# A change to a kernel

A Trainium2 kernel in raw Bass. Each change is traced through the code before it is run; then its result is given, and at the end why.

## The inputs

From the reference program:

~~~python
kernel_name = 'mk_gnn_preln_d1_gnn_r32_7f1e64'
_drawn_inputs = setup_inputs
def setup_inputs(seed: int=0):
    np.random.seed(seed)
    _w = jnp.asarray
    def _rec_inputs():
        import jax
        import jax.numpy as jnp
        _gk = jax.random.key(seed)
        x = -0.0003929 + 0.9999 * jax.random.normal(jax.random.fold_in(_gk, 1), (512, 1024), jnp.float32)
        _s = jax.random.randint(jax.random.fold_in(_gk, 2), (4096,), 0, 512, jnp.int32)
        _d = jax.random.randint(jax.random.fold_in(_gk, 3), (4096,), 0, 512, jnp.int32)
        _loop = jnp.arange(512, dtype=jnp.int32)
        src = jnp.concatenate([_s, _d, _loop])
        dst = jnp.concatenate([_d, _s, _loop])
        _o = jnp.argsort(dst, stable=True)
        src = src[_o]
        dst = dst[_o]
        return (x, src, dst)
    x, src, dst = _rec_inputs()
    def _L0_gnn_setup():
        import jax, jax.numpy as jnp
        import numpy as np
        NH, NO = (128, 384)
        N = NH + NO
        E_HH, E_OO, E_HO = (256, 1280, 512)
        E = E_HH + E_OO + E_HO
        D = 1024
        key = jax.random.key(seed)
        ks = jax.random.split(key, 12)
        w = lambda k, s: jax.random.normal(k, s, jnp.float32) * 0.02
        return {'n_f': jax.random.normal(ks[0], (N, D), jnp.float32), 'W_hh': w(ks[1], (2 * D, D)), 'b_hh': jnp.zeros((D,), jnp.float32), 'W_oo': w(ks[2], (2 * D, D)), 'b_oo': jnp.zeros((D,), jnp.float32), 'W_ho': w(ks[3], (2 * D, D)), 'b_ho': jnp.zeros((D,), jnp.float32), 'W_a': w(ks[4], (D, 1)), 'b_a': jnp.zeros((1,), jnp.float32), 'W_hn': w(ks[5], (2 * D, D)), 'b_hn': jnp.zeros((D,), jnp.float32), 'W_on': w(ks[6], (2 * D, D)), 'b_on': jnp.zeros((D,), jnp.float32), 'edge_src': jax.random.randint(ks[7], (E,), 0, N, jnp.int32), 'edge_dst': jax.random.randint(ks[8], (E,), 0, N, jnp.int32)}
    _L0_gnn_all = _L0_gnn_setup()
    _L0_gnn_in = {k: v for k, v in _L0_gnn_all.items() if k in ('W_hh', 'b_hh', 'W_oo', 'b_oo', 'W_ho', 'b_ho', 'W_a', 'b_a', 'W_hn', 'b_hn', 'W_on', 'b_on')}
    del _L0_gnn_all
    return {'x': x, 'src': src, 'dst': dst, 'L0_gnn_W_hh': _L0_gnn_in['W_hh'], 'L0_gnn_b_hh': _L0_gnn_in['b_hh'], 'L0_gnn_W_oo': _L0_gnn_in['W_oo'], 'L0_gnn_b_oo': _L0_gnn_in['b_oo'], 'L0_gnn_W_ho': _L0_gnn_in['W_ho'], 'L0_gnn_b_ho': _L0_gnn_in['b_ho'], 'L0_gnn_W_a': _L0_gnn_in['W_a'], 'L0_gnn_b_a': _L0_gnn_in['b_a'], 'L0_gnn_W_hn': _L0_gnn_in['W_hn'], 'L0_gnn_b_hn': _L0_gnn_in['b_hn'], 'L0_gnn_W_on': _L0_gnn_in['W_on'], 'L0_gnn_b_on': _L0_gnn_in['b_on']}
def setup_inputs(seed=0):
    import zlib
    import numpy as np
    out = dict(_drawn_inputs(seed))
    spreads = {'L0_gnn_b_hh': (0.0, 2.0),
     'L0_gnn_b_oo': (0.0, 2.0),
     'L0_gnn_b_ho': (0.0, 0.8),
     'L0_gnn_b_hn': (0.0, 0.1),
     'L0_gnn_b_on': (0.0, 0.1)}
    factors = {'L0_gnn_W_hh': 8.0, 'L0_gnn_W_oo': 8.0, 'L0_gnn_W_ho': 6.667, 'L0_gnn_W_a': 6.285}
    for name, (base, spread) in spreads.items():
        noise = np.random.default_rng([zlib.crc32(name.encode()), seed]).standard_normal(out[name].shape)
        drawn = base * np.exp(spread * noise) if base else spread * noise
        out[name] = jnp.asarray(drawn.astype(out[name].dtype))
    for name, factor in factors.items():
        out[name] = (out[name] * factor).astype(out[name].dtype)
    return out
~~~

## The kernel

This version passes the check below. Parts that the changes do not touch are left out, as marked.

~~~python
import concourse.bass as bass
from concourse import mybir
from contextlib import ExitStack
P = 128
N, D = 512, 1024
NB = N // P
KT = D // P
HALF = 512
NHALF = D // HALF
E_HH, E_OO = 256, 1280
E_HO = 8704 - E_HH - E_OO
T_HH, T_OO, T_HO = E_HH // P, E_OO // P, E_HO // P
T_ALL = T_HO + T_OO + T_HH
T_NODE = T_HO + T_OO
KC = 4
GROUPS = (0, T_HO // 4, T_HO // 2, T_NODE // 2, T_ALL // 2)
PH_HO, PH_OO, PH_HH, PH_TOP, PH_G = 0, 8, 16, 24, 32
CHUNKS = 40
RAW = 4
SPLIT = 2
TILES_COUNT = 10
TILES_OO = [3] * 8
TILES_HH = [2, 1, 1, 1, 2, 1, 1, 1]
TILES_TOP = [2, 1, 1, 1, 2, 1, 1, 1]
TILES_G = [2, 2, 2, 0, 0, 0, 0]
PEAK_HH, PEAK_HO = 3, 4
ORDER = (1, 2, 3, 0)
SLOTS = 4
RUN = T_HO // SLOTS
OO_RUNS = (0, 3, 6, 8)
HH_AT = 58
UNCHANGED = 1024.0
PACK = 4096
EMPTY = -3.0e38
TINY = 1.0e-30
EPS = 1e-5
def column(n):
    if n < T_HO:
        return RUN * (n % SLOTS) + n // SLOTS
    n -= T_HO
    return T_HO + OO_RUNS[n % SLOTS] + n // SLOTS
def build(nc, x, src, dst, w_chunks, biases, w_a, b_a, out):
    f32, f32r, bf16, f16 = mybir.dt.float32, mybir.dt.float32r, mybir.dt.bfloat16, mybir.dt.float16
    i32, i16 = mybir.dt.int32, mybir.dt.int16
    ALU = mybir.AluOpType
    ACT = mybir.ActivationFunctionType
    AX = mybir.AxisListType
    def dram(name, shape):
        return nc.dram_tensor(name, shape, f32, kind="Internal").ap()
# ... lines 50 to 53 left out
    with ExitStack() as ctx:
        def sb(name, shape, dt):
            return ctx.enter_context(nc.sbuf_tensor(name, shape, dt))
        def shared(*specs):
            got = []
            for spec in specs[:-1]:
                with nc.sbuf_tensor(*spec) as t:
                    got.append(t)
            return got + [sb(*specs[-1])]
        def sem(name):
            return ctx.enter_context(nc.semaphore(name))
        h_t = sb("h_t", [P, 2, KT, N], f32r)
        g_raw, raw = shared(("g_raw", [P, RAW, KC, HALF], f32r), ("raw", [P, RAW, KC, HALF], f32))
        x_again, w_hi = shared(("x_again", [P, NHALF, NB, HALF], f32), ("w_hi", [P, SPLIT, KC, HALF], f32r))
        w_lo = sb("w_lo", [P, SPLIT, KC, HALF], f32r)
        gath = sb("gath", [P, 2, SLOTS, D], f32)
        feat_hi, partial = shared(("feat_hi", [P, 2 * KT, E_HH], f32r), ("partial", [P, NB, D], f32))
        feat_lo, g_on_left, hh_rows, h_sb = shared(("feat_lo", [P, 2 * KT, E_HH], f32r),
                                                   ("g_on_left", [P, 2, NB, HALF], f32r),
                                                   ("hh_rows", [P, 2 * T_HH, D], f32), ("h_sb", [P, NB, D], f32))
        count_buf, att_t, stage = shared(("count_buf", [P, 2, NB, 2, N], bf16), ("att_t", [P, 2, NB, N], f32r),
# ... lines 75 to 85 left out
                   (h_t[:, 0, 0:NB], h_t[:, 0, NB:2 * NB])]
        att_hi, att_lo = att_t[:, 1], att_t[:, 0]
        wa = sb("wa", [P, D], f32)
        ba = sb("ba", [P, 1], f32)
        ident = sb("ident", [P, P], f32)
        warm = sb("warm", [P, 1], f32)
        zeros = sb("zeros", [P, P], f16)
        node_row = sb("node_row", [P, N], f16)
        i_src = sb("i_src", [P, T_ALL], i32)
        i_dst = sb("i_dst", [P, T_ALL], i32)
        f_src = sb("f_src", [P, T_ALL], f32)
        step_at = sb("step_at", [P, T_ALL], f32)
        f_dst = sb("f_dst", [P, T_ALL], f32)
# ... lines 99 to 116 left out
        bank = [ctx.enter_context(nc.psum_tensor(f"bank{i}", [P, HALF], f32)) for i in range(8)]
# ... lines 118 to 124 left out
        s_raw = [sem(f"raw_landed{i}") for i in range(RAW)]
        s_whi, s_wlo, s_wused = sem("weights_hi"), sem("weights_lo"), sem("weights_used")
# ... lines 127 to 132 left out
        s_esum, s_logit, s_scat = sem("edge_summed"), sem("logit_ready"), sem("logits_scattered")
# ... lines 134 to 145 left out
        def blocks(t):
            return t.rearrange("(b p) d -> p b d", p=P)
        @block.sync
        def _(sp):
            for b in range(NB):
                sp.dma_start(x_sb[:, b], x[b * P:(b + 1) * P, :]).then_inc(s_x[b], 16)
            for c in range(2):
                sp.dma_start(raw[:, c], w_chunks[c]).then_inc(s_raw[c], 16)
            for t0, tiles, e0 in ((0, T_HO, E_HH + E_OO), (T_HO, T_OO, E_HH), (T_NODE, T_HH, 0)):
                for to, of in ((i_src, src), (i_dst, dst)):
                    sp.dma_start(to[:, t0:t0 + tiles], of[e0:e0 + tiles * P].rearrange("(p t) -> p t", p=P)
                                  ).then_inc(s_idx, 16)
            for c in range(2, RAW):
                sp.dma_start(raw[:, c], w_chunks[c]).then_inc(s_raw[c], 16)
            sp.dma_start(wa[:, :], w_a.to_broadcast((P, D))).then_inc(s_const, 16)
            sp.dma_start(ba[:, :], b_a.to_broadcast((P, 1))).then_inc(s_const, 16)
            for n in range(2):
                sp.dma_start(bias[:, n], biases[n:n + 1, :].to_broadcast((P, D))).then_inc(s_bias, 16)
            sp.wait_ge(s_h, NB)
            sp.dma_start(blocks(h_dram), h_sb[:, :, :]).then_inc(s_hd, 16)
            sp.wait_ge(s_empty, 1)
            for t in pair_tab.values():
                sp.dma_start(t.rearrange("(p n) o -> p (n o)", p=P), stage[:, 0].rearrange("p b n -> p (b n)")
                              ).then_inc(s_tabs, 16)
            with sp.Fori(1, CHUNKS // RAW) as i:
                for s in range(RAW):
                    sp.wait_ge(s_wlo, 2 * RAW * i + 2 * (s + 1 - RAW))
                    sp.dma_start(raw[:, s], w_chunks[bass.ds(RAW * i + s, 1)].rearrange("o p k n -> (o p) k n")
                                 ).then_inc(s_raw[s], 16)
            for n in range(NB * NHALF):
                b, half = ORDER[n // NHALF], n % NHALF
                sp.wait_ge(s_out, n + 1)
                sp.dma_start(out[b * P:(b + 1) * P, half * HALF:(half + 1) * HALF],
                             partial[:, b, half * HALF:(half + 1) * HALF]).then_inc(s_stored, 16)
            sp.wait_ge(s_stored, 16 * NB * NHALF)
        @block.scalar
        def _(act):
            act.wait_ge(s_warm, 1)
            nc.scalar.activation(warm[:, :], warm[:, :], ACT.Sqrt)
            def std(b):
                act.wait_ge(s_var, b + 1)
                nc.scalar.activation(rstd[:, 1, b:b + 1], rstd[:, 0, b:b + 1], ACT.Sqrt).then_inc(s_std, 1)
            for b in range(NB):
# ... lines 189 to 192 left out
                nc.scalar.activation(h_sb[:, b], x_sb[:, b], ACT.Relu, bias=rstd[:, 3, b:b + 1],
                                     scale=rstd[:, 2, b:b + 1]).then_inc(s_h, 1)
            def split_hi(c, parts=(0, 1)):
                act.wait_ge(s_raw[c % RAW], 16 * (c // RAW + 1))
                if c >= SPLIT:
                    act.wait_ge(s_wused, c - SPLIT + 1)
                for n in parts:
                    k = slice(n * KC // 2, (n + 1) * KC // 2)
                    nc.scalar.activation(w_hi[:, c % SPLIT, k], raw[:, c % RAW, k], ACT.Copy).then_inc(s_whi, 1)
            def transposed_hi(first):
                for k in range(first, first + KT // 2):
                    act.wait_ge(s_tr, k + 1)
                    nc.scalar.activation(h_t[:, 0, k], bank[k][:, :], ACT.Copy).then_inc(s_thi, 1)
            split_hi(0, (0,))
            transposed_hi(0)
# ... lines 208 to 210 left out
            def store_half(tab, half, side):
                act.dma_start(blocks(tab)[:, :, half * HALF:(half + 1) * HALF], stage[:, side]
                              ).then_inc((s_pst, s_qst)[side], 16)
            def store_p(n, kind):
                act.wait_ge(s_pev, n + 2)
                store_half(node_tab[kind][0], n % 2, 0)
            def evacuate_q(n, kind):
                act.wait_ge(s_wused, 4 * (n + 1))
                if n:
                    act.wait_ge(s_qst, 16 * n)
                else:
                    act.wait_ge(s_tabs, 48)
                for b in range(NB):
                    i = nc.scalar.activation(stage[:, 1, b], bank[4 + b][:, :], ACT.Copy)
                i.then_inc(s_qev, 1)
                act.wait_ge(s_qev, n + 2)
                store_half(node_tab[kind][1], n % 2, 1)
# ... lines 228 to 238 left out
            def src_steps(g):
                if g >= 2:
                    act.wait_ge(s_oused, g - 1)
                for j in range(2):
                    t = 2 * g + j
                    i = nc.scalar.activation(row_src[:, g % 2, j], node_row[:, :], ACT.Sign, bias=step_at[:, t:t + 1])
                i.then_inc(s_steps, 1)
            def evacuate_sums(n):
                act.wait_ge(s_oused, GROUPS[n + 1])
                if n >= 2:
                    act.wait_ge(s_diff, 1)
                for b in range(2):
                    i = nc.scalar.activation(step_sums[:, n % 2, b], bank[2 * n + b][:, :], ACT.Copy)
                i.then_inc(s_cev, 1)
            def feature_hi(first):
                for k in range(first, first + KT // 2):
                    act.wait_ge(s_tr, KT + k + 1)
                    nc.scalar.activation(feat_hi[:, 2 * k:2 * k + 2].rearrange("p k e -> p (k e)"), bank[k][:, :],
                                         ACT.Copy).then_inc(s_thi, 1)
# ... lines 258 to 260 left out
            src_steps(0)
            src_steps(1)
            evacuate_q(1, "ho")
            feature_hi(0)
            feature_hi(KT // 2)
            split_hi(9)
            for g in range(2, GROUPS[1]):
                src_steps(g)
            act.wait_ge(s_qst, 32)
            evacuate_sums(0)
            for g in range(GROUPS[1], GROUPS[4]):
                src_steps(g)
                if g == GROUPS[2] + 1:
                    evacuate_sums(1)
            evacuate_sums(2)
            evacuate_sums(3)
            for n in (2, 3):
                split_hi(4 * n + 2)
                split_hi(4 * n + 3)
                store_p(n, "oo")
                split_hi(4 * n + 4)
                evacuate_q(n, "oo")
                split_hi(4 * n + 5)
            for c in range(18, 28):
                split_hi(c)
            act.wait_ge(s_hhlog, 1)
            for n in range(2):
                act.dma_start(bias[:, n], biases[3 + n:4 + n, :].to_broadcast((P, D))).then_inc(s_bias, 16)
            for c in range(28, 36):
                split_hi(c)
            def g_hi(q):
                act.wait_ge(s_wused, PH_G + 2 * q + 2)
                if q == 1:
                    act.wait_ge(s_part, 2)
                if q == 2:
                    act.wait_ge(s_wlo, 2 * (CHUNKS - 2))
                for b in range(NB):
                    i = nc.scalar.activation(g_split[q][0][:, b], bank[4 * (q % 2) + b][:, :], ACT.Copy)
                i.then_inc(s_ghi, 1)
            def exps(kind, ready, bias_at, order=range(NB)):
                act.wait_ge(s_peak, ready)
                for b in order:
                    nc.scalar.activation(tab_sb[kind][:, b], tab_sb[kind][:, b], ACT.Exp,
                                         bias=peak[:, bias_at, b:b + 1]).then_inc(s_exp, 1)
# ... lines 305 to 316 left out
            exps(1, 2, 5, ORDER)
            act.wait_ge(s_wused, CHUNKS)
            for half in range(NHALF):
                act.dma_start(x_again[:, half], blocks(x)[:, :, half * HALF:(half + 1) * HALF]).then_inc(s_xre, 16)
            for n, b in enumerate(ORDER):
                act.wait_ge(s_attr, n + 1)
                nc.scalar.activation(att_hi[:, b], bank[b][:, :], ACT.Copy).then_inc(s_athi, 1)
        @block.vector
        def _(dve):
            steps = [0]
            def step(i):
                steps[0] += 1
                i.then_inc(s_dve, 1)
                dve.wait_ge(s_dve, steps[0])
            def variance(b):
                dve.wait_ge(s_x[b], 16)
                for j in range(2):
                    i = nc.vector.bn_stats(stats[:, b, j], x_sb[:, b, j * HALF:(j + 1) * HALF])
                step(i)
                step(nc.vector.bn_aggr(mv[:, b], stats[:, b]))
                nc.vector.tensor_scalar(rstd[:, 0, b:b + 1], mv[:, b, 1:2], EPS, None, ALU.add).then_inc(s_var, 1)
            for b in range(0, NB, 2):
                pair = slice(b, b + 2)
# ... lines 340 to 346 left out
                step(nc.vector.tensor_scalar(half, half, -0.5, 1.5, ALU.mult, ALU.add))
                step(nc.vector.tensor_tensor(r, r, half, ALU.mult))
                nc.vector.scalar_tensor_tensor(out=rstd[:, 3, pair], in0=mv[:, pair, 0], scalar=-1.0, in1=r,
                                               op0=ALU.mult, op1=ALU.mult).then_inc(s_norm, 1)
            def split_lo(c, parts=(0, 1)):
                for n in parts:
                    k = slice(n * KC // 2, (n + 1) * KC // 2)
                    dve.wait_ge(s_whi, 2 * c + (n + 1))
                    nc.vector.tensor_tensor(w_lo[:, c % SPLIT, k], raw[:, c % RAW, k],
                                            w_hi[:, c % SPLIT, k].bitcast(f32), ALU.subtract).then_inc(s_wlo, 1)
            def transposed_lo(first):
                for k in range(first, first + KT // 2):
                    dve.wait_ge(s_thi, k + 1)
                    nc.vector.tensor_tensor(h_t[:, 1, k], bank[k][:, :], h_t[:, 0, k].bitcast(f32), ALU.subtract
                                            ).then_inc(s_tlo, 1)
            split_lo(0, (0,))
# ... lines 363 to 372 left out
            step(nc.vector.tensor_scalar(dst_block[:, 1], dst_block[:, 0], 1, None, ALU.bitwise_and))
            nc.vector.tensor_scalar(dst_at[:, 1], dst_block[:, 1], float(PACK - 1), 1.0, ALU.mult, ALU.add)
            step(nc.vector.tensor_tensor(dst_at[:, 0], dst_block[:, 0], dst_block[:, 1], ALU.add))
            step(nc.vector.tensor_scalar(dst_at[:, 0], dst_at[:, 0], -0.5 * P, None, ALU.mult))
            nc.vector.tensor_tensor(dst_at[:, 0], dst_at[:, 0], f_dst[:, :], ALU.add)
            step(nc.vector.tensor_tensor(same[:, 1:T_NODE], f_dst[:, 1:T_NODE], f_dst[:, 0:T_NODE - 1], ALU.is_equal))
            for first in (*range(0, T_HO, RUN), *(T_HO + at for at in OO_RUNS)):
                i = nc.vector.memset(same[:, first:first + 1], 0.0)
            step(i)
            nc.vector.scalar_tensor_tensor(out=q_index[:, :], in0=same[:, :], scalar=UNCHANGED, in1=f_dst[:, 0:T_NODE],
                                           op0=ALU.mult, op1=ALU.add)
            nc.vector.scalar_tensor_tensor(out=cell[:, :], in0=f_dst[:, 0:T_NODE], scalar=float(N),
                                           in1=f_src[:, 0:T_NODE], op0=ALU.mult, op1=ALU.add)
            nc.vector.scalar_tensor_tensor(out=pair_hh[:, :], in0=f_dst[:, T_NODE:T_ALL], scalar=float(N),
                                           in1=f_src[:, T_NODE:T_ALL], op0=ALU.mult, op1=ALU.add).then_inc(s_index, 1)
            def evacuate_p(n, half, slot):
                dve.wait_ge(s_wused, 4 * n + 2)
                for b in range(NB):
                    i = nc.vector.tensor_tensor(stage[:, 0, b], bank[b][:, :], bias[:, slot, bass.ds(half * HALF, HALF)],
                                                ALU.add)
                i.then_inc(s_pev, 1)
            def edges(n):
                slot, at = n % SLOTS, column(n)
                dve.wait_ge(s_prow[slot], 16 * (n // SLOTS) + 16)
                dve.wait_ge(s_qrow[slot], 16 * (n // SLOTS) + 16)
                p, q = edge_p[:, slot], edge_q[:, slot]
                nc.vector.tensor_tensor(p, p, q, ALU.add).then_inc(s_esum, 1)
                dve.wait_ge(s_esum, n + 1)
                nc.vector.scalar_tensor_tensor(out=p, in0=p, scalar=0.0, in1=wa[:, :], op0=ALU.max, op1=ALU.mult,
                                               accum_out=logit[:, at:at + 1]).then_inc(s_logit, 1)
            split_lo(2)
            split_lo(3)
            dve.wait_ge(s_bias, 32)
# ... lines 406 to 415 left out
            dve.wait_ge(s_pst, 32)
            def feature_lo(first):
                for k in range(first, first + KT // 2):
                    dve.wait_ge(s_thi, KT + k + 1)
                    hi, lo = (t[:, 2 * k:2 * k + 2].rearrange("p k e -> p (k e)") for t in (feat_hi, feat_lo))
                    dve.wait_ge(s_tr, 2 * KT)
                    nc.vector.tensor_tensor(lo, bank[k][:, :], hi.bitcast(f32), ALU.subtract).then_inc(s_tlo, 1)
            def one_hot(g):
                if g >= 2:
                    dve.wait_ge(s_oused, g - 1)
                for j in range(2):
                    t = 2 * g + j
                    i = nc.vector.tensor_scalar(row_dst[:, g % 2, j], node_row[:, 0:2 * P], dst_at[:, 0, t:t + 1],
                                                dst_at[:, 1, t:t + 1], ALU.is_equal, ALU.mult)
                i.then_inc(s_one, 1)
            one_hot(0)
            one_hot(1)
            def difference(to, n):
                dve.wait_ge(s_cev, n + 1)
                sums = step_sums[:, n % 2]
                nc.vector.tensor_tensor(to[:, :, 1:N], sums[:, :, 1:N], sums[:, :, 0:N - 1], ALU.subtract)
                for b in range(2):
                    i = nc.vector.tensor_tensor(to[:, b, 0:1], sums[:, b, 0:1], sums[:, b, N - 1:N], ALU.add)
                step(i)
            def upper(to, of):
                return nc.vector.tensor_scalar(to, of, 13, None, ALU.logical_shift_right)
            def lower(to, of):
                of = of.rearrange("p b n -> p (b n)").bitcast(i16).rearrange("p (b n h) -> p b n h", b=2, h=2)[:, :, :, 0]
                return nc.vector.tensor_scalar(of if to is None else to, of, 2 * PACK - 1, None, ALU.bitwise_and)
            def halves(of):
                return of.rearrange("p b n -> p (b n)").bitcast(i16).rearrange("p (b n h) -> p b n h", b=2, h=2)[:, :, :, 0]
            def double(to, of):
                return nc.vector.tensor_scalar(to, of, 2.0, None, ALU.mult)
            def counts_ho():
                difference(steps_a, 0)
                difference(steps_b, 1)
                upper(step_sums[:, 0], steps_a)
                step(upper(step_sums[:, 1], steps_b))
                nc.vector.tensor_tensor(step_sums[:, 0], step_sums[:, 0], step_sums[:, 1], ALU.add)
                lower(None, steps_a)
                step(lower(None, steps_b))
                nc.vector.tensor_tensor(counts[:, 0, 0:NB:2], halves(steps_a), halves(steps_b), ALU.add)
                step(double(counts[:, 0, 1:NB:2], step_sums[:, 0]))
            def counts_oo():
                difference(steps_b, 2)
                lower(counts[:, 1, 0:NB:2], steps_b)
                step(upper(step_sums[:, 0], steps_b))
                step(double(counts[:, 1, 1:NB:2], step_sums[:, 0]))
            def counts_hh():
                difference(step_sums[:, 0], 3)
                lower(counts[:, 2, 0:NB:2], step_sums[:, 0])
                step(upper(step_sums[:, 1], step_sums[:, 0]))
                double(counts[:, 2, 1:NB:2], step_sums[:, 1]).then_inc(s_diff, 1)
            feature_lo(0)
            feature_lo(KT // 2)
            one_hot(2)
            one_hot(3)
            split_lo(9)
            for n in range(TILES_COUNT):
                for g in range(4 + 3 * n, min(7 + 3 * n, GROUPS[4])):
                    one_hot(g)
                edges(n)
            counts_ho()
            dve.sem_inc(s_diff, 1)
            counts_oo()
            counts_hh()
            done = [TILES_COUNT]
            def tiles(n):
                for t in range(done[0], done[0] + n):
                    edges(t)
                done[0] += n
            for j in range(8):
                tiles(TILES_OO[j])
                split_lo(10 + j)
                if j in (1, 5):
                    half = j // 4
                    dve.wait_ge(s_pst, 32 + 16 * half)
                    dve.wait_ge(s_oused, GROUPS[4])
                    evacuate_p(2 + half, half, 1)
            for half in range(NHALF):
                for j in range(4):
# ... lines 497 to 499 left out
                    if j == 3:
                        dve.wait_ge(s_bias, 48)
                        dve.wait_ge(s_pst, 64)
                        dve.wait_ge(s_qst, 64)
                        dve.wait_ge(s_wused, PH_HH + 4 * half + 4)
                        for e in range(T_HH):
                            i = nc.vector.tensor_tensor(stage[:, 0, e], bank[4 * half + e][:, :],
# ... lines 507 to 515 left out
                        dve.wait_ge(s_hhhalf, half + 1)
            nc.vector.tensor_tensor(logit_hh[:, :], logit_half[:, 0], logit_half[:, 1], ALU.add).then_inc(s_hhlog, 1)
            for j in range(8):
                tiles(TILES_TOP[j])
                split_lo(26 + j)
                if j in (3, 7):
                    half = j // 4
                    dve.wait_ge(s_bias, 80)
                    dve.wait_ge(s_wused, PH_TOP + 4 * half + 4)
                    for b in range(NB):
                        i = nc.vector.tensor_tensor(partial[:, b, half * HALF:(half + 1) * HALF], bank[4 * half + b][:, :],
                                                    bias[:, min(b, 1), half * HALF:(half + 1) * HALF], ALU.add)
                    i.then_inc(s_part, 1)
            def g_lo(q):
                dve.wait_ge(s_ghi, q + 1)
                if q in (1, 2):
                    dve.wait_ge(s_wlo, 2 * (CHUNKS - 5 + 2 * q))
                for b in range(NB):
                    i = nc.vector.tensor_tensor(g_split[q][1][:, b], bank[4 * (q % 2) + b][:, :],
                                                g_split[q][0][:, b].bitcast(f32), ALU.subtract)
                i.then_inc(s_glo, 1)
            pk_ho, pk_hh, m1, m, bias1, bias2, drop, drop_exp = (peak[:, n] for n in range(8))
            def early_peak(kind, to):
                dve.wait_ge(s_tab[kind], 16)
                return nc.vector.tensor_reduce(to, tab_sb[kind], AX.X, ALU.max)
            for j in range(7):
                tiles(TILES_G[j])
                if j < 6:
                    split_lo(34 + j)
                if j in (1, 3, 5):
                    g_lo(j // 2)
                if j == PEAK_HH:
                    early_peak(2, pk_hh)
                if j == PEAK_HO:
                    step(early_peak(0, pk_ho))
                    step(nc.vector.tensor_tensor(m1, pk_ho, pk_hh, ALU.max))
                    step(nc.vector.tensor_scalar(m, m1, ba[:, 0:1], None, ALU.add))
                    nc.vector.tensor_scalar(bias1, m, -1.0, ba[:, 0:1], ALU.mult, ALU.add).then_inc(s_peak, 1)
            for n, kind in enumerate((0, 2)):
                for b in range(NB):
                    dve.wait_ge(s_exp, NB * n + b + 1)
                    i = nc.vector.tensor_tensor(tab_sb[kind][:, b], tab_sb[kind][:, b], counts[:, kind, b], ALU.mult)
            i.then_inc(s_weighed, 1)
            tiles(T_NODE - done[0])
            dve.wait_ge(s_tab[1], 16)
            step(nc.vector.tensor_reduce(pk_ho, tab_sb[1], AX.X, ALU.max))
            step(nc.vector.tensor_tensor(m, m1, pk_ho, ALU.max))
            nc.vector.tensor_tensor(drop, m1, m, ALU.subtract)
            step(nc.vector.tensor_scalar(pk_hh, m, ba[:, 0:1], None, ALU.add))
            nc.vector.tensor_scalar(bias2, pk_hh, -1.0, ba[:, 0:1], ALU.mult, ALU.add).then_inc(s_peak, 1)
            g_lo(3)
            def lower_att(n):
                b = ORDER[n]
                dve.wait_ge(s_athi, n + 1)
                nc.vector.tensor_tensor(att_lo[:, b], bank[b][:, :], att_hi[:, b].bitcast(f32), ALU.subtract
                                        ).then_inc(s_atlo, 1)
# ... lines 572 to 585 left out
            for n in range(NB * NHALF):
# ... lines 587 to 590 left out
                                                    scalar=den[:, 1, b:b + 1], in1=partial[:, b, cols],
                                                    op0=ALU.mult, op1=ALU.add))
                nc.vector.scalar_tensor_tensor(out=partial[:, b, cols], in0=partial[:, b, cols], scalar=0.0,
                                               in1=x_again[:, half, b], op0=ALU.max, op1=ALU.add).then_inc(s_out, 1)
        @block.tensor
        def _(pe):
            def products(to, hi, lo, slot, k, first, last):
                nc.tensor.matmul(to, hi, w_hi[:, slot, k], start=first, stop=False)
                nc.tensor.matmul(to, hi, w_lo[:, slot, k], start=False, stop=False)
                return nc.tensor.matmul(to, lo, w_hi[:, slot, k], start=False, stop=last)
            pe.wait_ge(s_iota, 1)
            for b in range(NB):
                pe.wait_ge(s_h, b + 1)
                for k in range(KT):
                    i = nc.tensor.transpose(bank[k][:, b * P:(b + 1) * P], h_sb[:, b, k * P:(k + 1) * P], ident[:, :])
                    if b == NB - 1:
                        i.then_inc(s_tr, 1)
            def weights(chunk, k):
                if k % (KC // 2) == 0:
                    pe.wait_ge(s_wlo, 2 * chunk + (k // (KC // 2) + 1))
            def node_products(base, body, i):
                for j in range(4):
                    if j == 0:
                        pe.wait_ge(s_pev, 1 + body + i)
                    if j == 2:
                        pe.wait_ge(s_qev, 1 + body + i)
                        if base == PH_OO:
                            pe.wait_ge(s_cev, 4)
                    for k in range(KC):
                        kk = KC * (j % 2) + k
                        weights(base + 4 * i + j, k)
                        if j < 2 and base == PH_HO:
                            pe.wait_ge(s_tlo, max(kk + 1, KT // 2))
                        for b in range(NB):
                            m = products(bank[4 * (j // 2) + b][:, :], h_t[:, 0, kk, b * P:(b + 1) * P],
                                         h_t[:, 1, kk, b * P:(b + 1) * P], j % SPLIT, k, kk == 0, kk == KT - 1)
                    m.then_inc(s_wused, 1)
            with pe.Fori(0, NHALF) as i:
                node_products(PH_HO, 0, i)
            def count_groups(n):
                for g in range(GROUPS[n], GROUPS[n + 1]):
                    pe.wait_ge(s_one, g + 1)
                    pe.wait_ge(s_steps, g + 1)
                    for j in range(2):
                        for b in range(2):
                            i = nc.tensor.matmul(bank[2 * n + b][:, :], row_dst[:, g % 2, j, b * P:(b + 1) * P],
                                                 row_src[:, g % 2, j], start=g + j == GROUPS[n],
                                                 stop=g + j == GROUPS[n + 1])
                    i.then_inc(s_oused, 1)
            def transpose_rows(first):
                for k in range(first, first + KT // 2):
                    for j in range(2):
                        side, kk = divmod(2 * k + j, KT)
                        for e in range(T_HH):
                            i = nc.tensor.transpose(bank[k][:, (2 * j + e) * P:(2 * j + e + 1) * P],
                                                    hh_rows[:, 2 * side + e, kk * P:(kk + 1) * P], ident[:, :])
                    i.then_inc(s_tr, 1)
            pe.wait_ge(s_pev, 3)
            pe.wait_ge(s_hh_rows, 64)
            transpose_rows(0)
            pe.wait_ge(s_qev, 3)
            transpose_rows(KT // 2)
            pe.wait_ge(s_tlo, KT + KT // 2)
            count_groups(0)
            count_groups(1)
            pe.wait_ge(s_tlo, 2 * KT)
            count_groups(2)
            count_groups(3)
            pe.wait_ge(s_cev, 2)
            with pe.Fori(0, NHALF) as i:
                node_products(PH_OO, 2, i)
            pe.wait_ge(s_pev, 5)
            pe.wait_ge(s_qev, 5)
            for half in range(NHALF):
                for j in range(4):
                    for k in range(KC):
                        weights(PH_HH + 4 * half + j, k)
                        kk = KC * j + k
                        for e in range(T_HH):
                            m = products(bank[4 * half + e][:, :], feat_hi[:, kk, e * P:(e + 1) * P],
                                         feat_lo[:, kk, e * P:(e + 1) * P], j % SPLIT, k, kk == 0, kk == 2 * KT - 1)
                    m.then_inc(s_wused, 1)
            for half in range(NHALF):
                pe.wait_ge(s_hhev, half + 1)
                for j in range(4):
                    for k in range(KC):
                        weights(PH_TOP + 4 * half + j, k)
                        kk = KC * (j // 2) + k
                        for b in (range(0, 1) if j % 2 == 0 else range(1, NB)):
                            m = products(bank[4 * half + b][:, :], h_t[:, 0, kk, b * P:(b + 1) * P],
                                         h_t[:, 1, kk, b * P:(b + 1) * P], j % SPLIT, k, kk == 0, kk == KT - 1)
                    m.then_inc(s_wused, 1)
            for q in range(4):
                if q < 2:
                    pe.wait_ge(s_part, q + 1)
                else:
                    pe.wait_ge(s_glo, q - 1)
                for j in range(2):
                    for k in range(KC):
                        weights(PH_G + 2 * q + j, k)
                        kk = KC * j + k
                        for b in range(NB):
                            m = products(bank[4 * (q % 2) + b][:, :], h_t[:, 0, kk, b * P:(b + 1) * P],
                                         h_t[:, 1, kk, b * P:(b + 1) * P], j % SPLIT, k, kk == 0, kk == KT - 1)
                    m.then_inc(s_wused, 1)
            pe.wait_ge(s_glo, 3)
            for n, b in enumerate(ORDER):
                pe.wait_ge(s_att, n + 1)
                for a in range(NB):
                    i = nc.tensor.transpose(bank[b][:, a * P:(a + 1) * P], att[:, b, a * P:(a + 1) * P], ident[:, :])
                i.then_inc(s_attr, 1)
            pe.wait_ge(s_glo, 4)
            for n in range(NB * NHALF):
                b, half = ORDER[n // NHALF], n % NHALF
                g_parts = g_split[half if b else 2 + half]
                pe.wait_ge(s_atlo, n // NHALF + 1 if n < 4 else NB)
                for a in range(NB):
                    hi, lo = att_hi[:, b, a * P:(a + 1) * P], att_lo[:, b, a * P:(a + 1) * P]
# ... lines 709 to 712 left out
                i.then_inc(s_fin, 1)
        @block.gpsimd
        def _(pool):
            nc.gpsimd.memset(warm[:, :], 1.0).then_inc(s_warm, 1)
            nc.gpsimd.memset(stage[:, 0], EMPTY).then_inc(s_empty, 1)
            nc.gpsimd.memset(ident[:, :], 0.0)
            nc.gpsimd.memset(zeros[:, :], 0.0)
            nc.gpsimd.iota(node_row[:, :], [[1, N]], base=0, channel_multiplier=0,
                           allow_small_or_imprecise_dtypes=True).then_inc(s_node, 1)
            pool.wait_ge(s_node, 1)
            nc.gpsimd.affine_select(out=ident[:, :], in_=ident[:, :], compare_op=ALU.not_equal, fill=1.0, base=0,
                                    pattern=[[-1, P]], channel_multiplier=1).then_inc(s_iota, 1)
            pool.wait_ge(s_index, 1)
            pool.wait_ge(s_hd, 16)
            pool.wait_ge(s_tr, KT)
            for side, nodes in ((0, i_src), (1, i_dst)):
                for e in range(T_HH):
# ... lines 730 to 733 left out
            def load_table(kind):
                name = ("ho", "oo", "hh")[kind]
                pool.dma_start(tab_sb[kind], pair_tab[name].rearrange("(b p n) o -> p b (n o)", p=P, n=N)
                               ).then_inc(s_tab[kind], 16)
            def p_rows(n):
                kind, slot, at = "ho" if n < T_HO else "oo", n % SLOTS, column(n)
                nc.gpsimd.indirect_dma_start(edge_p[:, slot], None, node_tab[kind][0][:, :],
                                             bass.IndirectOffsetOnAxis(ap=i_src[:, at:at + 1], axis=0)
                                             ).then_inc(s_prow[slot], 16)
            def q_rows(n):
                kind, slot, at = "ho" if n < T_HO else "oo", n % SLOTS, column(n)
                nc.gpsimd.indirect_dma_start(edge_q[:, slot], None, node_tab[kind][1][:, :],
                                             bass.IndirectOffsetOnAxis(ap=q_index[:, at:at + 1], axis=0),
                                             bounds_check=N - 1, oob_is_err=False).then_inc(s_qrow[slot], 16)
            def scatter(n):
                kind, at = "ho" if n < T_HO else "oo", column(n)
                nc.gpsimd.indirect_dma_start(pair_tab[kind][:, :], bass.IndirectOffsetOnAxis(ap=cell[:, at:at + 1], axis=0),
                                             logit[:, at:at + 1], None).then_inc(s_scat, 16)
            pool.wait_ge(s_tabs, 48)
            pool.wait_ge(s_norm, 2)
# ... lines 754 to 789 left out
def kernel(x, src, dst, L0_gnn_W_hh, L0_gnn_b_hh, L0_gnn_W_oo, L0_gnn_b_oo, L0_gnn_W_ho, L0_gnn_b_ho,
# ... lines 791 to 794 left out
    def chunks(w, first, n, half):
        w = np.asarray(w).reshape(2 * KT, P, NHALF, HALF)[first:first + n * KC, :, half]
        return w.reshape(n, KC, P, HALF).transpose(0, 2, 1, 3)
# ... lines 798 to 808 left out
    args = [nc.dram_tensor(name, a.shape, mybir.dt.from_np(a.dtype), kind="ExternalInput").ap()
            for name, a in arrays.items()]
    out = nc.dram_tensor("out", (N, D), mybir.dt.float32, kind="ExternalOutput").ap()
# ... lines 812 to 814 left out
~~~

## The check

Each version is built for the chip and then run in the instruction-level simulator with its race detector on. The run must end, and the outputs must be finite and agree with the reference within bounds. A version can fail by a data race, a semaphore race, a deadlock, NaN or inf, wrong values, a read of memory that it has not written, or a refusal by the build. The simulator fills memory that was never written with NaN and refuses most reads of bytes that still belong to an earlier tile.

## Change 1, to the kernel above

~~~diff
--- before.py
+++ after.py
@@ -17,18 +17,18 @@
 PH_HO, PH_OO, PH_HH, PH_TOP, PH_G = 0, 8, 16, 24, 32
 CHUNKS = 40
 RAW = 4
-SPLIT = 2
-TILES_COUNT = 10
-TILES_OO = [3] * 8
-TILES_HH = [2, 1, 1, 1, 2, 1, 1, 1]
-TILES_TOP = [2, 1, 1, 1, 2, 1, 1, 1]
-TILES_G = [2, 2, 2, 0, 0, 0, 0]
-PEAK_HH, PEAK_HO = 3, 4
+SPLIT = 3
+TILES_COUNT = 7
+TILES_OO = [2, 2, 3, 2, 2, 3, 2, 3]
+TILES_HH = [1, 1, 1, 1, 2, 1, 1, 1]
+TILES_TOP = [1, 1, 1, 1, 2, 1, 1, 1]
+TILES_G = [3, 3, 2, 3, 3, 2, 3]
+PEAK_HH, PEAK_HO = 5, 6
 ORDER = (1, 2, 3, 0)
-SLOTS = 4
-RUN = T_HO // SLOTS
-OO_RUNS = (0, 3, 6, 8)
-HH_AT = 58
+SLOTS = 5
+HO_RUNS = (0, 12, 23, 34, 45)
+OO_RUNS = (0, 2, 4, 6, 8)
+HH_AT = 52
 UNCHANGED = 1024.0
 PACK = 4096
 EMPTY = -3.0e38
@@ -36,7 +36,7 @@
 EPS = 1e-5
 def column(n):
     if n < T_HO:
-        return RUN * (n % SLOTS) + n // SLOTS
+        return HO_RUNS[n % SLOTS] + n // SLOTS
     n -= T_HO
     return T_HO + OO_RUNS[n % SLOTS] + n // SLOTS
 def build(nc, x, src, dst, w_chunks, biases, w_a, b_a, out):
@@ -65,7 +65,7 @@
         h_t = sb("h_t", [P, 2, KT, N], f32r)
         g_raw, raw = shared(("g_raw", [P, RAW, KC, HALF], f32r), ("raw", [P, RAW, KC, HALF], f32))
         x_again, w_hi = shared(("x_again", [P, NHALF, NB, HALF], f32), ("w_hi", [P, SPLIT, KC, HALF], f32r))
-        w_lo = sb("w_lo", [P, SPLIT, KC, HALF], f32r)
+        w_lo = g_raw
         gath = sb("gath", [P, 2, SLOTS, D], f32)
         feat_hi, partial = shared(("feat_hi", [P, 2 * KT, E_HH], f32r), ("partial", [P, NB, D], f32))
         feat_lo, g_on_left, hh_rows, h_sb = shared(("feat_lo", [P, 2 * KT, E_HH], f32r),
@@ -89,7 +89,6 @@
         ba = sb("ba", [P, 1], f32)
         ident = sb("ident", [P, P], f32)
         warm = sb("warm", [P, 1], f32)
-        zeros = sb("zeros", [P, P], f16)
         node_row = sb("node_row", [P, N], f16)
         i_src = sb("i_src", [P, T_ALL], i32)
         i_dst = sb("i_dst", [P, T_ALL], i32)
@@ -167,11 +166,9 @@
             for t in pair_tab.values():
                 sp.dma_start(t.rearrange("(p n) o -> p (n o)", p=P), stage[:, 0].rearrange("p b n -> p (b n)")
                               ).then_inc(s_tabs, 16)
-            with sp.Fori(1, CHUNKS // RAW) as i:
-                for s in range(RAW):
-                    sp.wait_ge(s_wlo, 2 * RAW * i + 2 * (s + 1 - RAW))
-                    sp.dma_start(raw[:, s], w_chunks[bass.ds(RAW * i + s, 1)].rearrange("o p k n -> (o p) k n")
-                                 ).then_inc(s_raw[s], 16)
+            for c in range(RAW, CHUNKS):
+                sp.wait_ge(s_wused, c - RAW + 1)
+                sp.dma_start(raw[:, c % RAW], w_chunks[c]).then_inc(s_raw[c % RAW], 16)
             for n in range(NB * NHALF):
                 b, half = ORDER[n // NHALF], n % NHALF
                 sp.wait_ge(s_out, n + 1)
@@ -264,6 +261,7 @@
             feature_hi(0)
             feature_hi(KT // 2)
             split_hi(9)
+            split_hi(10)
             for g in range(2, GROUPS[1]):
                 src_steps(g)
             act.wait_ge(s_qst, 32)
@@ -275,13 +273,13 @@
             evacuate_sums(2)
             evacuate_sums(3)
             for n in (2, 3):
-                split_hi(4 * n + 2)
                 split_hi(4 * n + 3)
                 store_p(n, "oo")
                 split_hi(4 * n + 4)
+                split_hi(4 * n + 5)
                 evacuate_q(n, "oo")
-                split_hi(4 * n + 5)
-            for c in range(18, 28):
+                split_hi(4 * n + 6)
+            for c in range(19, 28):
                 split_hi(c)
             act.wait_ge(s_hhlog, 1)
             for n in range(2):
@@ -292,8 +290,6 @@
                 act.wait_ge(s_wused, PH_G + 2 * q + 2)
                 if q == 1:
                     act.wait_ge(s_part, 2)
-                if q == 2:
-                    act.wait_ge(s_wlo, 2 * (CHUNKS - 2))
                 for b in range(NB):
                     i = nc.scalar.activation(g_split[q][0][:, b], bank[4 * (q % 2) + b][:, :], ACT.Copy)
                 i.then_inc(s_ghi, 1)
@@ -350,10 +346,11 @@
                                                op0=ALU.mult, op1=ALU.mult).then_inc(s_norm, 1)
             def split_lo(c, parts=(0, 1)):
                 for n in parts:
-                    k = slice(n * KC // 2, (n + 1) * KC // 2)
                     dve.wait_ge(s_whi, 2 * c + (n + 1))
-                    nc.vector.tensor_tensor(w_lo[:, c % SPLIT, k], raw[:, c % RAW, k],
-                                            w_hi[:, c % SPLIT, k].bitcast(f32), ALU.subtract).then_inc(s_wlo, 1)
+                    for k in range(n * KC // 2, (n + 1) * KC // 2):
+                        i = nc.vector.tensor_tensor(w_lo[:, c % RAW, k], raw[:, c % RAW, k],
+                                                    w_hi[:, c % SPLIT, k].bitcast(f32), ALU.subtract)
+                    i.then_inc(s_wlo, 1)
             def transposed_lo(first):
                 for k in range(first, first + KT // 2):
                     dve.wait_ge(s_thi, k + 1)
@@ -376,7 +373,7 @@
             step(nc.vector.tensor_scalar(dst_at[:, 0], dst_at[:, 0], -0.5 * P, None, ALU.mult))
             nc.vector.tensor_tensor(dst_at[:, 0], dst_at[:, 0], f_dst[:, :], ALU.add)
             step(nc.vector.tensor_tensor(same[:, 1:T_NODE], f_dst[:, 1:T_NODE], f_dst[:, 0:T_NODE - 1], ALU.is_equal))
-            for first in (*range(0, T_HO, RUN), *(T_HO + at for at in OO_RUNS)):
+            for first in (*HO_RUNS, *(T_HO + at for at in OO_RUNS)):
                 i = nc.vector.memset(same[:, first:first + 1], 0.0)
             step(i)
             nc.vector.scalar_tensor_tensor(out=q_index[:, :], in0=same[:, :], scalar=UNCHANGED, in1=f_dst[:, 0:T_NODE],
@@ -396,7 +393,9 @@
                 dve.wait_ge(s_prow[slot], 16 * (n // SLOTS) + 16)
                 dve.wait_ge(s_qrow[slot], 16 * (n // SLOTS) + 16)
                 p, q = edge_p[:, slot], edge_q[:, slot]
-                nc.vector.tensor_tensor(p, p, q, ALU.add).then_inc(s_esum, 1)
+                for cols in (slice(0, HALF), slice(HALF, D)):
+                    i = nc.vector.tensor_tensor(p[:, cols], p[:, cols], q[:, cols], ALU.add)
+                i.then_inc(s_esum, 1)
                 dve.wait_ge(s_esum, n + 1)
                 nc.vector.scalar_tensor_tensor(out=p, in0=p, scalar=0.0, in1=wa[:, :], op0=ALU.max, op1=ALU.mult,
                                                accum_out=logit[:, at:at + 1]).then_inc(s_logit, 1)
@@ -472,7 +471,7 @@
             one_hot(3)
             split_lo(9)
             for n in range(TILES_COUNT):
-                for g in range(4 + 3 * n, min(7 + 3 * n, GROUPS[4])):
+                for g in range(4 + 5 * n, min(9 + 5 * n, GROUPS[4])):
                     one_hot(g)
                 edges(n)
             counts_ho()
@@ -529,7 +528,7 @@
             def g_lo(q):
                 dve.wait_ge(s_ghi, q + 1)
                 if q in (1, 2):
-                    dve.wait_ge(s_wlo, 2 * (CHUNKS - 5 + 2 * q))
+                    dve.wait_ge(s_wused, CHUNKS - 5 + 2 * q)
                 for b in range(NB):
                     i = nc.vector.tensor_tensor(g_split[q][1][:, b], bank[4 * (q % 2) + b][:, :],
                                                 g_split[q][0][:, b].bitcast(f32), ALU.subtract)
@@ -542,8 +541,8 @@
                 tiles(TILES_G[j])
                 if j < 6:
                     split_lo(34 + j)
-                if j in (1, 3, 5):
-                    g_lo(j // 2)
+                if j in (2, 5):
+                    g_lo(j // 3)
                 if j == PEAK_HH:
                     early_peak(2, pk_hh)
                 if j == PEAK_HO:
@@ -551,12 +550,13 @@
                     step(nc.vector.tensor_tensor(m1, pk_ho, pk_hh, ALU.max))
                     step(nc.vector.tensor_scalar(m, m1, ba[:, 0:1], None, ALU.add))
                     nc.vector.tensor_scalar(bias1, m, -1.0, ba[:, 0:1], ALU.mult, ALU.add).then_inc(s_peak, 1)
+            tiles(T_NODE - done[0])
+            g_lo(2)
             for n, kind in enumerate((0, 2)):
                 for b in range(NB):
                     dve.wait_ge(s_exp, NB * n + b + 1)
                     i = nc.vector.tensor_tensor(tab_sb[kind][:, b], tab_sb[kind][:, b], counts[:, kind, b], ALU.mult)
             i.then_inc(s_weighed, 1)
-            tiles(T_NODE - done[0])
             dve.wait_ge(s_tab[1], 16)
             step(nc.vector.tensor_reduce(pk_ho, tab_sb[1], AX.X, ALU.max))
             step(nc.vector.tensor_tensor(m, m1, pk_ho, ALU.max))
@@ -594,10 +594,10 @@
                                                in1=x_again[:, half, b], op0=ALU.max, op1=ALU.add).then_inc(s_out, 1)
         @block.tensor
         def _(pe):
-            def products(to, hi, lo, slot, k, first, last):
-                nc.tensor.matmul(to, hi, w_hi[:, slot, k], start=first, stop=False)
-                nc.tensor.matmul(to, hi, w_lo[:, slot, k], start=False, stop=False)
-                return nc.tensor.matmul(to, lo, w_hi[:, slot, k], start=False, stop=last)
+            def products(to, hi, lo, c, k, first, last):
+                nc.tensor.matmul(to, hi, w_hi[:, c % SPLIT, k], start=first, stop=False)
+                nc.tensor.matmul(to, hi, w_lo[:, c % RAW, k], start=False, stop=False)
+                return nc.tensor.matmul(to, lo, w_hi[:, c % SPLIT, k], start=False, stop=last)
             pe.wait_ge(s_iota, 1)
             for b in range(NB):
                 pe.wait_ge(s_h, b + 1)
@@ -623,10 +623,10 @@
                             pe.wait_ge(s_tlo, max(kk + 1, KT // 2))
                         for b in range(NB):
                             m = products(bank[4 * (j // 2) + b][:, :], h_t[:, 0, kk, b * P:(b + 1) * P],
-                                         h_t[:, 1, kk, b * P:(b + 1) * P], j % SPLIT, k, kk == 0, kk == KT - 1)
+                                         h_t[:, 1, kk, b * P:(b + 1) * P], base + 4 * i + j, k, kk == 0, kk == KT - 1)
                     m.then_inc(s_wused, 1)
-            with pe.Fori(0, NHALF) as i:
-                node_products(PH_HO, 0, i)
+            for half in range(NHALF):
+                node_products(PH_HO, 0, half)
             def count_groups(n):
                 for g in range(GROUPS[n], GROUPS[n + 1]):
                     pe.wait_ge(s_one, g + 1)
@@ -657,8 +657,8 @@
             count_groups(2)
             count_groups(3)
             pe.wait_ge(s_cev, 2)
-            with pe.Fori(0, NHALF) as i:
-                node_products(PH_OO, 2, i)
+            for half in range(NHALF):
+                node_products(PH_OO, 2, half)
             pe.wait_ge(s_pev, 5)
             pe.wait_ge(s_qev, 5)
             for half in range(NHALF):
@@ -668,7 +668,7 @@
                         kk = KC * j + k
                         for e in range(T_HH):
                             m = products(bank[4 * half + e][:, :], feat_hi[:, kk, e * P:(e + 1) * P],
-                                         feat_lo[:, kk, e * P:(e + 1) * P], j % SPLIT, k, kk == 0, kk == 2 * KT - 1)
+                                         feat_lo[:, kk, e * P:(e + 1) * P], PH_HH + 4 * half + j, k, kk == 0, kk == 2 * KT - 1)
                     m.then_inc(s_wused, 1)
             for half in range(NHALF):
                 pe.wait_ge(s_hhev, half + 1)
@@ -678,7 +678,7 @@
                         kk = KC * (j // 2) + k
                         for b in (range(0, 1) if j % 2 == 0 else range(1, NB)):
                             m = products(bank[4 * half + b][:, :], h_t[:, 0, kk, b * P:(b + 1) * P],
-                                         h_t[:, 1, kk, b * P:(b + 1) * P], j % SPLIT, k, kk == 0, kk == KT - 1)
+                                         h_t[:, 1, kk, b * P:(b + 1) * P], PH_TOP + 4 * half + j, k, kk == 0, kk == KT - 1)
                     m.then_inc(s_wused, 1)
             for q in range(4):
                 if q < 2:
@@ -691,7 +691,7 @@
                         kk = KC * j + k
                         for b in range(NB):
                             m = products(bank[4 * (q % 2) + b][:, :], h_t[:, 0, kk, b * P:(b + 1) * P],
-                                         h_t[:, 1, kk, b * P:(b + 1) * P], j % SPLIT, k, kk == 0, kk == KT - 1)
+                                         h_t[:, 1, kk, b * P:(b + 1) * P], PH_G + 2 * q + j, k, kk == 0, kk == KT - 1)
                     m.then_inc(s_wused, 1)
             pe.wait_ge(s_glo, 3)
             for n, b in enumerate(ORDER):
@@ -716,7 +716,6 @@
             nc.gpsimd.memset(warm[:, :], 1.0).then_inc(s_warm, 1)
             nc.gpsimd.memset(stage[:, 0], EMPTY).then_inc(s_empty, 1)
             nc.gpsimd.memset(ident[:, :], 0.0)
-            nc.gpsimd.memset(zeros[:, :], 0.0)
             nc.gpsimd.iota(node_row[:, :], [[1, N]], base=0, channel_multiplier=0,
                            allow_small_or_imprecise_dtypes=True).then_inc(s_node, 1)
             pool.wait_ge(s_node, 1)
~~~

### Trace

1. Hunks in order.
   - Constants: `SPLIT` 2→3, `SLOTS` 4→5, new tile lists, `HO_RUNS`, `OO_RUNS`, `HH_AT`, peak positions.
   - `column` uses `HO_RUNS`.
   - `w_lo = g_raw` puts the low part over `raw`.
   - `zeros` goes.
   - SP reloads wait on `s_wused`, not `s_wlo`.
   - ACT: `split_hi` calls shift one chunk earlier, and `g_hi(2)` loses its `s_wlo` wait.
   - DVE: `split_lo` works per k into `c % RAW`; the add in `edges` is in halves; `one_hot` batches are 5; `g_lo(1)` and `g_lo(2)` wait on `s_wused` and move; the last tiles come before the weighing.
   - PE: operands are indexed by chunk, and two `Fori` loops become Python loops.
   - Pool: the `zeros` memset goes.

2. Space. `w_lo` frees 4·2·2048 = 16384 B. `w_hi` grows from 16384 to 24576 B, and `gath` from 32768 to 40960 B. Removing `zeros` frees 256 B. The sum falls by 256 B. `x_again` is 16384 B and fits under `w_hi`.

3. Is `w_lo` written before `raw` is finished with? `split_lo(c)` part n waits `s_whi >= 2c+n+1`, so ACT has read those k. Each subtract reads `raw[:, c % RAW, k]` and writes the same addresses, element for element, with no offset. Both inputs and the output are in SBUF at equal size. A partial overlap would be the danger in the two-port mode, but `tensor_tensor` has none, and this overlap is exact. PE reads `g_raw` as f32r, written by DVE under that name, after `s_wlo >= 2*chunk + part + 1`. The increment sits on the second k, which follows the first on the strict FIFO of VectorE.

4. Slot reuse. Chunk 4 goes to slot 0 and SP waits `s_wused >= 1`, so chunk 0 has been consumed. Chunk 20 waits 17 (chunk 16 used), and chunk 39 waits 36 (chunk 35, slot 3). `s_wused` comes from the last matmul of the chunk, and matmuls complete in program order. The lost `s_wlo` wait is covered, since PE could use the chunk only after it. `w_hi`: chunk 3 waits 1, chunk 39 waits 37 (chunk 36, slot 0). Chunk 2 needs no wait because slot 2 is fresh.

5. PE indices. The bases 0, 8, 16, 24, 32 plus `4 * i + j` or `2 * q + j` give chunks 0 to 39, matching `weights(...)` in each phase. `half` is a Python int, so `% SPLIT` is legal.

6. Does the new SP wait close a cycle? Raw c needs `s_wused >= c-3`. The old `split_hi(c)` needed c-1, which was stronger, so no left-out ACT sequence meets a later requirement. New ACT order: 9, 10, counts, 11, store_p(2), 12, 13, evacuate_q(2), 14, 15, store_p(3), 16, 17, evacuate_q(3), 18, then 19 to 27; every chunk comes once.
   - Chunk 10 waits 8, already met by `evacuate_q(1)`.
   - Chunk 13 waits 11, so chunk 10 must be used. PE there wants `s_qev >= 3` and `s_cev >= 4`, both earlier on ACT.
   - Chunk 15 waits 13. PE wants `s_pev >= 4`, which DVE gives after `split_lo(11)`.
   - Chunk 17 waits 15. PE wants `s_qev >= 4`, from `evacuate_q(2)`, earlier on ACT.
   No cycle.

7. Runs. `T_HO` = 7168/128 = 56, `T_OO` = 10. Of n = 0..55, slot 0 takes 12 and the others 11: starts 0, 12, 23, 34, 45, end 56. OO gives 2 per run: 0, 2, 4, 6, 8. Tile 56 is physical slot 1 but run 0, and tile 61 is again slot 1 with the next column. So the skipped Q rows reuse the right slot, and the first column of each run has `same` cleared. `edges` leaves `q` intact. The wait count 16*(n//5)+16 is right: tile 55 is the 12th of slot 0.

8. Tile totals: 7 counted, 19 in OO gives 26, 9 in HH gives 35 (its call is left out), 9 in TOP gives 44, 19 in G gives 63, then 3 more reach 66. At the HO peak 63 are done, above 56; at the HH peak 60 are done, above `HH_AT` = 52. `one_hot` batches: 4..8, 9..13, up to 29..33, then an empty range at n=6; all 34 groups are covered.

9. G phase. DVE runs `split_lo(34)`, 35, 36, `g_lo(0)`, 37, 38, 39, `g_lo(1)`, peak, remaining tiles, `g_lo(2)`.
   - Chunks 32 to 35 need no `s_glo`, so `g_hi(0)` (34) and `g_hi(1)` (36) are reachable.
   - PE q=2 wants `s_glo >= 1`, given before `split_lo(37)`. Chunk 39's `split_hi` wants 37, i.e. chunk 36, which is then reachable.
   - `g_lo(1)` waits 37: chunk 36 needs only that.
   - PE q=3 wants `s_glo >= 2`. `g_lo(2)` waits 39, which is chunk 38, the first of q=3.
   The banks are protected: q=3 overwrites banks 4–7 after `g_lo(1)`, and the transposes wait for `s_glo >= 3`.

10. Does a G part overwrite a live low weight? The old waits 74 and 78 point at slots 0 and 2, last used by chunks 36 and 38. The new waits 37 and 39 cover their PE reads. `g_hi(2)`'s old wait of 76 points at slot 1, chunk 37; `s_wused >= 38` covers it. The `g_split` list is only partly printed (left out: kernel), but its waits agree with this.

11. Could ACT sit in the first `exps` before `split_hi(39)`? The peak increment now follows `split_lo(39)`, where it previously preceded it. The ACT lines there are left out. Nothing printed puts the exponentials ahead of the last split, so this stays a residual risk of a hang. Pool's loop with `HH_AT`, `s_scat` and `load_table` is also unseen. The moved remaining tiles need only Pool gathers, and the weighing still waits on `s_exp`.

12. `edges`: two half adds, with `s_esum` on the second, before the full-width reader. FIFO order and the wait close it. No printed line still reads `zeros`. The Pool memset removed carried no increment.

13. Weighing. No printed line yields a fault. The riskiest new access is the in-place low part in `raw`, reloaded by SP; `sp.wait_ge(s_wused, c - RAW + 1)` closes it. Residual doubt lies in the unseen ACT and Pool orders, where a deadlock would be the likeliest form. The forecast is a pass.

Verdict before the run: it passes the check (chance of passing: 79 in 100).

### Result

The version passed the check. It also gave the right result on a Trainium2 chip.

## Why change 1 passed

A near version deadlocked:

~~~text
DeadlockException: Deadlock detected!
simulate(): machine quiescent with 27 timeline(s) still parked — deadlock:
  core 0 I-2294: parked on SemWait { wait: SyncWait { sync_type: semaphore, id: 134, ant_name: Some("onehot_ready"), wait_mode: sem_ge_imm, wait_value: Some(26), wait_reg: None }, receive_overhead_ns: 12 }
  core 0 I-368: parked on SemWait { wait: SyncWait { sync_type: semaphore, id: 135, ant_name: Some("onehot_used"), wait_mode: sem_ge_imm, wait_value: Some(26), wait_reg: None }, receive_overhead_ns: 8 }
[cut]
~~~

From that version to this one:

~~~diff
--- before.py
+++ after.py
@@ -472,5 +472,5 @@
             split_lo(9)
             for n in range(TILES_COUNT):
-                for g in range(4 + 3 * n, min(7 + 3 * n, GROUPS[4])):
+                for g in range(4 + 5 * n, min(9 + 5 * n, GROUPS[4])):
                     one_hot(g)
                 edges(n)
~~~

Cutting `TILES_COUNT` from 10 to 7 endangers the counting loop, whose batches must still cover all 34 groups before `counts_ho()`. `range(4 + 5 * n, min(9 + 5 * n, GROUPS[4]))` does it: groups 0 to 3 are issued ahead, n = 0 to 5 issue 4..8 up to 29..33, and n = 6 is empty.

The near version kept `range(4 + 3 * n, min(7 + 3 * n, GROUPS[4]))`. Over seven tiles it ends at group 24, so `s_one` stops at 25. The message shows a wait on `onehot_ready` at 26, which fits the tensor queue's `pe.wait_ge(s_one, g + 1)` for g = 25. It also shows `onehot_used` awaited at 26, likely `src_steps(27)` with `act.wait_ge(s_oused, g - 1)`.

The vector queue has left the loop and, likely (its entry is cut), waits in `difference(steps_b, 1)` for `s_cev` 2. `evacuate_sums(1)` comes only after `src_steps(29)` and needs 28 groups used. So all three queues stay parked behind the 26th `s_one` increment, which is never issued.

In the original, 4 + 3·10 = 34 met the total exactly. The deciding rule comes from the code: a semaphore wait needs that many increments issued at all, and ahead of any block of the issuing queue that depends on that wait.

The trace in hindsight. The forecast was right. Step 8 decided it: "all 34 groups are covered" recounts as 4 + 6·5 = 34, the very count the near version missed at 25. The final step ranked the in-place low part as riskiest; that access is sound by steps 3 and 4. Steps 10 and 11 rested partly on left-out lines (`g_split`, the ACT lines around the first `exps`, the Pool loop with `HH_AT`). The pass settles step 11's doubt: no hang there in the simulator, and the chip run gave the right result.

To carry over. When a change alters the trip count of a loop that also issues batches of other work, recount the batch total against what the consumer queues wait for before the issuing queue blocks on their result.
